# A change to a kernel

A Trainium2 kernel in raw Bass. Each change is traced through the code before it is run; then its result is given, and at the end why.

## The inputs

From the reference program:

~~~python
kernel_name = 'mk_flamingo_gated_d2_seqx_r4_66d0e7'
~~~

The reference program's inputs, by name, type and shape:

~~~text
x: float32 [16, 128, 1024]
ctx_4096: float32 [16, 128, 1024]
mask_1x1xSxS2_bk0: bool [1, 1, 128, 128]
g_xattn: float32 [2]
g_ffn: float32 [2]
L0_xattn_Wq: float32 [512, 128]
L0_xattn_Wk: float32 [512, 128]
L0_xattn_Wv: float32 [512, 128]
L0_xattn_Wo: float32 [128, 512]
L0_xattn_bo: float32 [128]
L0_xattn_g: float32 [1, 128, 1]
L0_ffn_Wb: float32 [1024, 1024]
L0_ffn_bias: float32 [1024]
L0_ffn_Wr: float32 [8, 1024]
L0_ffn_A: float32 [8, 16, 1024]
L0_ffn_Bm: float32 [8, 1024, 16]
L1_xattn_Wq: float32 [1024, 4096]
L1_xattn_Wk: float32 [1024, 1024]
L1_xattn_Wv: float32 [1024, 1024]
L1_xattn_Wo: float32 [4096, 1024]
L1_ffn_weight: float32 [1024, 1024]
L1_ffn_bias: float32 [1024]
L1_ffn_gate_w: float32 [8, 1024]
L1_ffn_in_channel_scale: float32 [8, 1024]
L1_ffn_out_channel_scale: float32 [8, 1024]
~~~

## The kernel

This version passes the check below. Parts that the changes do not touch are left out, as marked.

~~~python
from contextlib import ExitStack
import math
import numpy as np
import concourse.bass as bass
from concourse import mybir
F32 = mybir.dt.float32
F32R = mybir.dt.float32r
U8 = mybir.dt.uint8
U32 = mybir.dt.uint32
ALU = mybir.AluOpType
ACT = mybir.ActivationFunctionType
AX = mybir.AxisListType
P = 128
BANK = 512
FIRST = 1
BATCH, SEQ, DM = 16, 128, 1024
KT = DM // P
EPS = 1e-5
FLOOR = 16512
class Arena:
    def __init__(self, nc, prefix, at):
        self.nc, self.prefix, self.at, self.begins = nc, prefix, at, {}
    def __call__(self, name, shape, dt=F32, over=None):
        at = self.at if over is None else self.begins[over]
        self.begins[name] = at
        if over is None:
            self.at = at + -(-4 * math.prod(shape[1:]) // 32) * 32
        return self.nc.alloc_sbuf_tensor_at(self.prefix + name, shape, dt, offset=at)
class Stage:
# ... lines 30 to 36 stand in the diff
    VW = 4
    VC = VW * HD
# ... lines 39 to 44 stand in the diff
        sems.append(nc.alloc_semaphore(name="c_" + name))
        return sems[-1]
    cx = {"raw": [], "lo": [], "hi": []}
    for g in range(NGRP):
        cx["lo"].append(sb(f"cx{g}_lo", [P, KT, BANK], F32R))
        cx["hi"].append(sb(f"cx{g}_hi", [P, KT, BANK], F32R))
        cx["raw"].append(sb(f"cx{g}_raw", [P, KT, BANK], over=f"cx{g}_lo"))
    wk = {"lo": sb("wk_lo", [P, KT, HD], F32R), "hi": sb("wk_hi", [P, KT, HD], F32R),
          "raw": sb("wk_raw", [P, KT, HD], over="wk_lo")}
    wv = {"lo": sb("wv_lo", [P, KT, VC], F32R), "hi": sb("wv_hi", [P, KT, VC], F32R),
          "raw": sb("wv_raw", [P, KT, VC], over="wv_lo")}
    k_sb = [sb(f"k{i}", [P, 2, BANK], F32R) for i in range(2)]
    k_raw = [sb(f"k_raw{i}", [P, 2, BANK], over=f"k{i}") for i in range(2)]
    v_sb = [sb(f"v{i}", [P, 2, VC], F32R) for i in range(2)]
    rot = sb("rot", [P, BANK])
    cos, sin = sb("cos", [P, SEQ]), sb("sin", [P, SEQ])
# ... lines 61 to 66 stand in the diff
    wv_land = [sem(f"wv_land{i}") for i in range(PIECES)]
    wk_land, table_in = sem("wk_land"), sem("table_in")
    cx_hi, cx_lo_dve, cx_lo_pool = sem("cx_hi"), sem("cx_lo_dve"), sem("cx_lo_pool")
    wk_hi, wk_lo, wv_hi = sem("wk_hi"), sem("wk_lo"), sem("wv_hi")
    wv_lo_dve, wv_lo_pool = sem("wv_lo_dve"), sem("wv_lo_pool")
    made, emptied = sem("made"), sem("emptied")
    v_hi, rot_done, k_hi, k_lo = sem("v_hi"), sem("rot_done"), sem("k_hi"), sem("k_lo")
# ... lines 74 to 79 stand in the diff
        return j * (PER_J + NGRP) + PER_J + g + 1
    def v_count(j, i):
        return j * PER_J + i + 1
    def k_count(j, g):
        return j * NGRP + g + 1
    def half(j):
        return j * PER_J // BATCH
# ... lines 87 to 90 left out
    def after(engine, done, count):
        if count > 0:
            engine.wait_ge(done, count)
# ... lines 94 to 97 left out
    def low(engine, buf, view):
        return engine.tensor_tensor(view(buf["lo"]), view(buf["raw"]), view(buf["hi"]).bitcast(F32), ALU.subtract)
    sp, pool, act, dve, pe = nc.sync, nc.gpsimd, nc.scalar, nc.vector, nc.tensor
    def load_cx(b):
        sp.dma_start(tokens(b)(cx["raw"]), ctxT[b]).then_inc(cx_land[b], 16)
    def load_wv(q):
        if q > 0:
            sp.wait_ge(made, made_v(q * NKV // 2 - 1, PER_J - 1))
        src = Wv.rearrange("(k p) (q n) -> q p k n", p=P, n=VC)[q]
        for i in range(PIECES):
            sp.dma_start(piece(i)(wv["raw"]), piece(i)(src)).then_inc(wv_land[i], 16)
# ... lines 109 to 113 left out
    def store_k(j, g):
        n = k_count(j, g)
        sp.wait_ge(k_lo, n)
        sp.dma_start(k_out[g * NKV + j], k_sb[n % 2][:, :, :].bitcast(F32)).then_inc(k_store[n % 2], 16)
    def store_v(j, i):
        n, b = v_count(j, i), batch(j, i)
        first = (b // NB) * NKV + VW * half(j)
        cols = slice((b % NB) * HD, (b % NB + 1) * HD)
        sp.wait_ge(emptied, made_v(j, i))
        for m in range(2):
# ... lines 124 to 130 stand in the diff
        act.wait_ge(cx_land[b], 16)
        round_hi(cx, tokens(b)).then_inc(cx_hi, 1)
    def wv_round(q):
# ... lines 134 to 139 left out
    def v_round(j, i):
# ... lines 141 to 143 left out
        A(v_sb[n % 2][:, 0, :], bank(made_v(j, i))[:, :], ACT.Copy).then_inc(v_hi, 1)
    def k_round(j, g):
        n = k_count(j, g)
        act.wait_ge(rot_done, n)
        A(k_sb[n % 2][:, 0, :], k_raw[n % 2][:, 1, :], ACT.Copy).then_inc(k_hi, 1)
    V = nc.vector
    def cx_low_dve(b):
        dve.wait_ge(cx_hi, b + 1)
        low(V, cx, tokens(b)).then_inc(cx_lo_dve, 1)
    def wk_low(j):
        dve.wait_ge(wk_hi, j + 1)
        low(V, wk, lambda t: t[:, :, :]).then_inc(wk_lo, 1)
    def wv_low_dve(q):
        for i in range(1, PIECES, 2):
            dve.wait_ge(wv_hi, PIECES * q + i + 1)
            low(V, wv, piece(i)).then_inc(wv_lo_dve, 1)
# ... lines 160 to 164 left out
    def rotate(j, g):
        n, u = k_count(j, g), made_k(j, g)
        src, mid, r = bank(u), P // 2, rot
# ... lines 168 to 175 left out
        V.tensor_tensor(by_batch(k_raw[n % 2][:, 1, :]), by_batch(src[:, :]), w(cos, 0, P), ALU.mult)
        after(dve, rot_done, n - 1)
        V.tensor_tensor(by_batch(r[mid:P, :]), by_batch(src[0:mid, :]), w(sin, 0, mid), ALU.mult)
# ... lines 179 to 184 stand in the diff
            low(G, wv, piece(i)).then_inc(wv_lo_pool, 1)
    def cx_low(b):
        pool.wait_ge(cx_hi, b + 1)
        low(G, cx, tokens(b)).then_inc(cx_lo_pool, 1)
    def finish_k(j, g):
# ... lines 190 to 192 left out
        G.tensor_tensor(t, t, rot[:, :], ALU.add).then_inc(rot_done, 1)
# ... lines 194 to 228 left out
    def run(early):
# ... lines 230 to 232 left out
        def _(_):
# ... lines 234 to 236 left out
            G.memset(ones[:, :], 1.0).then_inc(const_pool, 1)
            G.memset(ident[:, :], 0.0).then_inc(const_pool, 1)
            pool.wait_ge(const_pool, 2)
            G.affine_select(out=ident[:, :], in_=ident[:, :], compare_op=ALU.not_equal, fill=1.0,
                            base=0, pattern=[[-1, P]], channel_multiplier=1).then_inc(const_pool, 1)
# ... lines 242 to 249 stand in the diff
                        wv_low(1)
        @block.sync
        def _(_):
# ... lines 253 to 255 left out
                load_cx(b)
            load_wk(0)
            for dst, src in ((cos, cos_t), (sin, sin_t), (m8, mask)):
# ... lines 259 to 274 stand in the diff
                sp.wait_ge(k_store[i], 16 * NKV * NGRP // 2)
                sp.wait_ge(v_store[i], 32 * NKV * PER_J // 2)
        @block.scalar
        def _(_):
            cx_round(0)
            wv_round(0)
            for b in range(1, 4):
                cx_round(b)
            wk_round(0)
# ... lines 284 to 289 stand in the diff
                    if j > 0 and i == 0:
# ... lines 291 to 296 stand in the diff
                        wv_round(1)
        @block.vector
        def _(_):
# ... lines 300 to 305 left out
            def mask_tables():
# ... lines 307 to 311 left out
                V.tensor_tensor(cos_q[:, :], cos[:, :], sees[:, :], ALU.mult).then_inc(const_dve, 1)
                V.tensor_tensor(sin_q[:, :], sin[:, :], sees[:, :], ALU.mult).then_inc(const_dve, 1)
# ... lines 314 to 335 left out
        def _(_):
            for j in range(NKV):
                if j == 1:
                    pe.wait_ge(const_dve, 1)
                    pe.wait_ge(const_pool, 3)
# ... lines 341 to 350 left out
def linear_attention_moe_stage(nc, banks, pairs, x_in, c_in, cT_in, WqT, WkT, Wv, WoT, bo, g_norm, gate_x, gate_f, WbT, bias, AT, WrT,
# ... lines 352 to 358 left out
    sb = Arena(nc, "a_", FLOOR)
    def sem(name):
        sems.append(nc.alloc_semaphore(name="a_" + name))
        return sems[-1]
# ... lines 363 to 365 left out
    raw, lo, hi = {}, {}, {}
    def split(n):
        lo[n] = sb(n + "_lo", shapes[n], F32R)
        hi[n] = sb(n + "_hi", shapes[n], F32R)
        raw[n] = sb(n + "_f", shapes[n], over=n + "_lo")
# ... lines 371 to 379 left out
    part = {n: {"hi": hi[n], "lo": lo[n]} for n in shapes}
    wq, wk, wb, cc, xn, xT = (part[n] for n in ("wq", "wk", "wb", "cc", "xn", "xT"))
# ... lines 382 to 399 left out
    gate_sb = sb("gate", [P, 1])
    tgf, tgx, gn = sb("tgf", [P, 1]), sb("tgx", [P, 1]), sb("gn", [P, 1])
    x3, x2_, x1_ = (sb(f"x{i}", [P, DM]) for i in (3, 2, 1))
# ... lines 403 to 422 left out
    LN = {n: {k: sem(f"ln_{n}_{k}") for k in ("moments", "mean", "rstd", "done")} for n in ("x", "1", "2")}
    xn_hi_done, xn_lo_done, c_hi_done, c_lo_done = (sem(n) for n in ("xn_hi", "xn_lo", "c_hi", "c_lo"))
# ... lines 425 to 439 left out
    for u, unit in enumerate(in_turn):
# ... lines 441 to 446 left out
    def after(engine, done, count):
        if count > 0:
            engine.wait_ge(done, count)
    def steps(step):
        for s in range(-1, BATCH + 3 + 1):
            step(s)
# ... lines 453 to 458 left out
    def half(i):
        return slice(i * BANK, (i + 1) * BANK)
    def quad(i):
        return slice(4 * i, 4 * i + 4)
    sp, pool, act, dve, pe = nc.sync, nc.gpsimd, nc.scalar, nc.vector, nc.tensor
    def load_x(b, early=False):
        if exists(b) and (b > 0 or early):
            after(sp, x_store[b % 4], 16 * (b // 4))
            after(sp, LN["2"]["done"], b - 3)
            sp.dma_start(x_sb[b % 4][:, :], x_in[b]).then_inc(x_land[b % 4], 16)
    def load_c(b, early=False):
# ... lines 470 to 472 left out
    def load_ct(b, early=False):
# ... lines 474 to 476 left out
    def store_x(b):
        if exists(b):
            sp.wait_ge(x2_done, b + 1)
            sp.dma_start(x_out[b], x_sb[b % 4][:, :]).then_inc(x_store[b % 4], 16)
# ... lines 481 to 494 left out
    def load_wqk():
        sp.dma_start(raw["wk"][:, :], WkT).then_inc(wqk_in, 16)
        sp.dma_start(raw["wq"][:, :], WqT).then_inc(wqk_in, 16)
    TT = nc.gpsimd.tensor_tensor
    def low(n, at=lambda t: t):
        return TT(at(lo[n]), at(raw[n]), at(hi[n]).bitcast(F32), ALU.subtract)
# ... lines 501 to 507 left out
    def rstd_x(b, early=False):
# ... lines 509 to 516 left out
    def c_lo(b, early=False):
        if exists(b) and (b > 0 or early):
            pool.wait_ge(c_hi_done, b + 1)
            low("cc", lambda t: t[:, :]).then_inc(c_lo_done, 1)
    def xn_lo(b, early=False):
        if exists(b) and (b > 0 or early):
            pool.wait_ge(xn_hi_done, b + 1)
            low("xn", lambda t: t[:, :]).then_inc(xn_lo_done, 1)
    def x_lo(b):
        if exists(b):
            pool.wait_ge(xT_hi, b + 1)
            pool.wait_ge(turned["h"], b + 1)
            low("xT", lambda t: t[:, :, :]).then_inc(xT_lo, 1)
# ... lines 530 to 549 left out
    def add_bias(b):
        if exists(b):
            pool.wait_ge(LN["1"]["done"], b + 1)
# ... lines 553 to 569 left out
    A = nc.scalar.activation
    def keep(kind, b, r, dst):
        unit = (kind, b, r)
# ... lines 573 to 636 left out
    def xn_hi(b, early=False):
# ... lines 638 to 641 left out
    def c_hi(b, early=False):
# ... lines 643 to 670 left out
    def moments_x(b, early=False):
# ... lines 672 to 674 left out
    def aggregate_x(b, early=False):
        if exists(b) and (b > 0 or early):
            aggregate("x", b)
    def normal_x(b, early=False):
# ... lines 679 to 812 left out
    def turn(kind, b, r, src):
        unit = (kind, b, r)
        if unit in bank_free:
# ... lines 816 to 922 left out
        load_x(0, early=True)
        load_vo()
        load_c(0, early=True)
        load_ct(0, early=True)
    def first_pool():
        constants()
        rstd_x(0, early=True)
    def first_low():
        wqk_low()
        xn_lo(0, early=True)
    def first_moments():
        moments_x(0, early=True)
        aggregate_x(0, early=True)
    early = {"sync": (first_loads, load_wqk),
             "act": (lambda: c_hi(0, early=True), wqk_hi_parts, lambda: xn_hi(0, early=True)),
             "dve": (first_moments, lambda: normal_x(0, early=True)),
             "pool": (first_pool, lambda: c_lo(0, early=True), first_low)}
    def run(spent, next_stage):
# ... lines 941 to 998 left out
        def _(_):
            step(-1)
            for dst, src in ((gn, g_norm), (tgx, gate_x), (gate_sb, gate_f), (bo_row, bo), (tgb, bias), (prio_sb, prio),
                             (bm, BmT)):
                sp.dma_start(dst[:, :], src).then_inc(const_in, 16)
            sp.dma_start(ar[:, :, 0:ER], AT).then_inc(const_in, 16)
            sp.dma_start(ar[:, :, ER:ER + NE], WrT).then_inc(const_in, 16)
            for k in range(KT):
                sp.dma_start(raw["wb"][:, k, :], WbT[k * P:(k + 1) * P, :]).then_inc(wb_in[k // 4], 16)
# ... lines 1008 to 1022 left out
        def _(_):
            def step(s):
                if s == 0:
                    act.wait_ge(avo_made, 1)
                    A(avo[:, :, :], blocks(p_k[:, :], H), ACT.Copy).then_inc(avo_out, 1)
                if s == 1:
                    act.wait_ge(const_in, 16 * 9)
                    A(tgx[:, :], tgx[:, :], ACT.Tanh).then_inc(gates, 1)
                    A(tgf[:, :], gate_sb[:, :], ACT.Tanh).then_inc(gates, 1)
# ... lines 1032 to 1154 left out
        def _(_):
# ... lines 1156 to 1216 left out
                n_turn(s - 2, 1)
                k_project(s + 1, 2)
            steps(step)
# ... lines 1220 to 1226 stand in the diff
    NGRP = BATCH // NB
    CAP = 30.0
    SCALE = 0.08838834764831845 / CAP
    NR = G
    NU = NB * (DM // BANK)
    HALVES = 2
    sb = Arena(nc, "g_", FLOOR)
    def sem(name):
        return nc.alloc_semaphore(name="g_" + name)
    def split(n, shape):
        lo, hi = sb(n + "_lo", shape, F32R), sb(n + "_hi", shape, F32R)
        return {"lo": lo, "hi": hi, "raw": sb(n + "_raw", shape, over=n + "_lo")}
    wq, xn = split("wq", [P, KT, G * HD]), split("xn", [P, KT, BANK])
# ... lines 1240 to 1243 left out
    rot_b, rsum = sb("rot_b", [P, BANK]), sb("rsum", [P, BANK])
    ones, ones_r = sb("ones", [P, P]), sb("ones_r", [P, P], F32R)
    wo, at = split("wo", [P, G, DM]), split("at", [P, G, BANK])
    res, tg = sb("res", [P, NB, DM]), sb("tg", [P, 1])
    k = {"hi": k_sb[:, 0, :], "lo": k_sb[:, 1, :]}
    v = {"hi": v_sb[:, 0, :], "lo": v_sb[:, 1, :]}
    wo_last = {t: wq[t][:, :, :].rearrange("p (h a) n -> p h (a n)", h=G) for t in ("raw", "hi", "lo")}
    keep, cos_q, sin_q = kept_tiles
    p_proj, p_s, p_y = banks[0:2], banks[2:4], banks[6:8]
    p_pv, p_sum = [banks[4], p_proj[1]], banks[5]
# ... lines 1254 to 1261 stand in the diff
    q_proj = sem("q_proj")
    rot_mul, rot_done, rot_hi, rot_lo = sem("rot_mul"), sem("rot_done"), sem("rot_hi"), sem("rot_lo")
    s_done, tanh_done, exp_done, masked = sem("s_done"), sem("tanh_done"), sem("exp_done"), sem("masked")
# ... lines 1265 to 1271 stand in the diff
            self.g, self.j, self.n = g, j, g * NKV + j
            self.first, self.last = first, last
            self.group_start = group_start and not first
            self.group_end = group_end and not last
            self.j_next = 0 if group_end else j + 1
            self.res_group = g - 1 if self.group_start else g
    def steps(engine, body):
        def group(g, first=False, last=False):
            body(Step(g, 0, first=first, group_start=True))
            with engine.Fori(1, NKV - 1) as j:
                body(Step(g, j))
            body(Step(g, NKV - 1, group_end=True, last=last))
        group(0, first=True)
        with engine.Fori(1, NGRP - 1) as g:
            group(g)
        group(NGRP - 1, last=True)
    def one(view, i):
        return view[bass.ds(i, 1)].rearrange("o p k n -> (o p) k n")
    def rows_of(view, i):
        return view[bass.ds(i, 1)].rearrange("o t d -> (o t) d")
    def half(name, i):
        if name == "xn":
            return lambda t: t[:, :, i * (BANK // 2):(i + 1) * (BANK // 2)]
        n = (KT if name == "wq" else G) // 2
        return lambda t: t[:, i * n:(i + 1) * n, :]
    def part(name, i, piece):
        if name == "xn":
            c = (2 * i + piece) * SEQ
            return lambda t: t[:, :, c:c + SEQ]
        n = (KT if name == "wq" else G) // 4
        m = (2 * i + piece) * n
        return lambda t: t[:, m:m + n, :]
    def bcols(b):
        return slice(b * SEQ, (b + 1) * SEQ)
    def heads(t):
        return t.rearrange("p (h t) -> p h t", h=G)
    def subtract_hi(engine, buf, view):
        return engine.tensor_tensor(view(buf["lo"]), view(buf["raw"]), view(buf["hi"]).bitcast(F32), ALU.subtract)
    sp, pool, act, dve, pe = nc.sync, nc.gpsimd, nc.scalar, nc.vector, nc.tensor
# ... lines 1311 to 1316 stand in the diff
                .then_inc(land[name][b // 2], 16)
    def load_k(n):
        sp.dma_start(k_sb[:, :, :].bitcast(F32), one(k_in, n)).then_inc(k_land, 16)
# ... lines 1320 to 1326 stand in the diff
        sp.wait_ge(y_added, FIRST + (z.n - 1) * NU + 2 * b + 2)
        sp.dma_start(rows_of(x_out, (z.g - 1) * NB + b), res[:, b, :]).then_inc(res_out[b], 16)
    def reload(z, b):
        sp.wait_ge(res_out[b], z.g * 16)
        sp.dma_start(res[:, b, :], rows_of(x_in, z.g * NB + b)).then_inc(res_in, 16)
    def body_sp(z):
        n = z.n
        if not z.last:
# ... lines 1335 to 1341 stand in the diff
            for b in range(NB - 1):
                store_res(z, b)
        if z.last:
            sp.wait_ge(s_done, FIRST + n * NB + 1)
            load_halves("wo", wo_last, one(Wo_v, z.j))
        sp.wait_ge(y_done, FIRST + n * NU)
        if not z.last:
            load_halves("wo", wo, one(Wo_v, z.j))
# ... lines 1350 to 1353 left out
        if not z.last:
            sp.wait_ge(pv_done, FIRST + n * NB + NB)
            load_v(n + 1)
        if z.group_start:
            reload(z, NB - 1)
    def xn_split(g, i):
# ... lines 1360 to 1368 stand in the diff
    def rotated(n, i):
        pool.wait_ge(rot_mul, FIRST + n * NR + i + 1)
        dst = q["raw"][:, i, :]
        nc.gpsimd.tensor_tensor(dst, dst, rot_b[:, :], ALU.add).then_inc(rot_done, 1)
# ... lines 1373 to 1385 stand in the diff
            pool.wait_ge(prob_hi, FIRST + n * NB + b + 1)
            subtract_hi(nc.gpsimd, prob[b % 2], lambda t: t[:, :]).then_inc(prob_lo, 1)
# ... lines 1388 to 1414 stand in the diff
        attn_split(3)
        if not z.last:
            for i in range(NR):
                rotated(n + 1, i)
                if i < 2:
                    wo_split(n, i, wo)
    A = nc.scalar.activation
    def round_hi(buf, view):
        return A(view(buf["hi"]), view(buf["raw"]), ACT.Copy)
    def quarters(name, buf, count, done, which):
        for m in which:
            loads = 2 if name == "xn" else 1
            act.wait_ge(land[name][m // 2], 16 * loads * count)
            round_hi(buf, part(name, m // 2, m % 2)).then_inc(done, 1)
    def rot_round(n, i):
# ... lines 1430 to 1438 stand in the diff
        n = z.n
        def softmax(b):
            e = prob[b % 2]["raw"][:, :]
            act.wait_ge(s_done, FIRST + n * NB + b + 1)
            act.wait_ge(pv_done, FIRST + n * NB + max(b - 1, 0))
            A(e, p_s[b % 2][:, :], ACT.Tanh, scale=SCALE).then_inc(tanh_done, 1)
            act.wait_ge(tanh_done, FIRST + n * NB + b + 1)
            A(e, e, ACT.Exp, scale=CAP).then_inc(exp_done, 1)
        def softmax_hi(b):
            act.wait_ge(masked, FIRST + n * NB + b + 1)
            round_hi(prob[b % 2], lambda t: t[:, :]).then_inc(prob_hi, 1)
        def attn_hi(b):
            act.wait_ge(attn_done, FIRST + n * NB + b + 1)
            round_hi(at, lambda t: t[:, :, bcols(b)]).then_inc(at_hi, 1)
        softmax(0)
# ... lines 1454 to 1460 stand in the diff
        attn_hi(0)
# ... lines 1462 to 1479 stand in the diff
        if not z.last:
            for i in range(NR):
                rot_round(n + 1, i)
                if i == 0:
                    quarters("wo", wo, n + 1, wo_hi, range(4))
    V = nc.vector
    def wo_split_dve(n, m, buf):
        dve.wait_ge(wo_hi, FIRST + n * 4 + m + 1)
        subtract_hi(V, buf, part("wo", m // 2, m % 2)).then_inc(wo_lo_dve, 1)
    def rotate(n, i):
        src = p_proj[i % 2]
        a = q["raw"][:, i, :]
        cos, sin = cos_q, sin_q
        mid = P // 2
        dve.wait_ge(q_proj, FIRST + n * NR + i + 1)
        dve.wait_ge(rot_done, FIRST + n * NR + i)
# ... lines 1496 to 1505 left out
    def first_xn_low():
        for done in (wo_lo_dve, rot_mul, y_added, masked, rsum_done, attn_done):
            dve.sem_inc(done, 1)
        for i in range(2, 4):
            dve.wait_ge(xn_hi, FIRST + i + 1)
            subtract_hi(V, xn, part("xn", i // 2, i % 2)).then_inc(xn_lo_dve, 1)
# ... lines 1512 to 1519 left out
    def body_dve(z):
# ... lines 1521 to 1525 left out
        def mask_probs(b):
            e = prob[b % 2]["raw"][:, :]
            dve.wait_ge(exp_done, FIRST + n * NB + b + 1)
            V.tensor_tensor(heads(e), heads(e), keep[:, :].rearrange("p (o t) -> p o t", o=1)
                            .to_broadcast([P, G, SEQ]), ALU.mult).then_inc(masked, 1)
# ... lines 1531 to 1536 left out
            V.tensor_tensor(at["raw"][:, :, bcols(b)], heads(p_pv[b % 2][:, :]), heads(rsum[:, :]), ALU.mult)\
# ... lines 1538 to 1557 left out
        if z.last:
            wo_split_dve(n, 3, wo_last)
        if not z.last:
            for i in range(NR):
                rotate(n + 1, i)
                if 1 <= i < 3:
                    wo_split_dve(n, i + 1, wo)
# ... lines 1565 to 1577 stand in the diff
            pe.wait_ge(rot_mul, FIRST + n * NR + max(h - 1, 0))
            projection(p_proj[h % 2], wq, slice(h * HD, (h + 1) * HD), xn, n if h == 0 else None)\
                .then_inc(q_proj, 1)
    def scores(n, b):
        if b == 0:
            pe.wait_ge(rot_lo, FIRST + (n + 1) * NR)
            pe.wait_ge(k_land, 16 * n + 16)
        pe.wait_ge(tanh_done, FIRST + n * NB + max(b - 1, 0))
        for t, (p, r) in enumerate(SPLIT):
# ... lines 1587 to 1589 left out
    def values(n, b):
        pe.wait_ge(prob_lo, FIRST + n * NB + b + 1)
# ... lines 1592 to 1601 left out
    def output(n, u, w, heads_=range(G)):
        b, half_ = u // 2, u % 2
        if heads_[0] == 0:
            if half_ == 0:
                pe.wait_ge(at_lo, FIRST + n * NB + b + 1)
            pe.wait_ge(y_added, FIRST + n * NU + max(u - 1, 0))
        for h in heads_:
            if u == 0:
                if h < 2:
                    pe.wait_ge(wo_lo, FIRST + n * 2 + h + 1)
                else:
                    pe.wait_ge(wo_lo_dve, FIRST + n * 2 + h - 1)
# ... lines 1614 to 1618 left out
    def attend(n, first=False):
        def out(u, heads_=range(G)):
            if not first:
                output(n - 1, u, wo, heads_)
        out(0)
        out(1)
        scores(n, 0)
        scores(n, 1)
        out(2)
        scores(n, 2)
        values(n, 0)
        out(3)
        out(4, range(0, 2))
        scores(n, 3)
        values(n, 1)
        out(4, range(2, G))
        out(5)
        out(6, range(0, 1))
        values(n, 2)
# ... lines 1638 to 1643 stand in the diff
        f = None
        stack = ExitStack()
        block = stack.enter_context(nc.Block())
        @block.gpsimd
        def _(_):
# ... lines 1649 to 1651 left out
            nc.gpsimd.memset(ones[:, :], 1.0).then_inc(const_pool, 1)
# ... lines 1653 to 1655 left out
            pool.wait_ge(q_proj, FIRST + NGRP * NKV * NR)
            f.early["pool"][0]()
        @block.sync
        def _(_):
            sp.dma_start(tg[:, :], gate).then_inc(const_in, 16)
            load_k(0)
            load_v(0)
            for b in range(NB):
                sp.dma_start(res[:, b, :], x_in[b]).then_inc(res_in, 16)
            steps(sp, body_sp)
            f.early["sync"][0]()
            for b in range(NB):
                sp.wait_ge(y_added, FIRST + (NGRP * NKV - 1) * NU + 2 * b + 2)
                sp.dma_start(x_out[(NGRP - 1) * NB + b], res[:, b, :]).then_inc(res_out[b], 16)
# ... lines 1670 to 1672 left out
        def _(_):
            act.wait_ge(const_in, 16)
            A(tg[:, :], tg[:, :], ACT.Tanh).then_inc(const_act, 1)
            act.wait_ge(const_pool, FIRST + 1)
            A(ones_r[:, :], ones[:, :], ACT.Copy).then_inc(const_act, 1)
# ... lines 1678 to 1682 left out
        def _(_):
            dve.wait_ge(const_act, FIRST + 1)
# ... lines 1685 to 1687 left out
            for u in range(NU):
                f.early["dve"][u]()
                add_output(NGRP * NKV - 1, u)
            f.early["dve"][NU]()
        @block.tensor
        def _(_):
            for done in (q_proj, s_done, sum_done, pv_done, y_done):
                pe.sem_inc(done, 1)
            last = NGRP * NKV - 1
            pe.wait_ge(xn_lo, FIRST + 2)
# ... lines 1698 to 1709 stand in the diff
                    pe.wait_ge(attn_done, FIRST + NGRP * NKV * NB)
                f.early["pe"][u]()
        stack.close()
        return f
    return Stage(early, run)
def sign_ffn_stage(nc, banks, x_in, gate, signW, bias, gate_wT, in_scale3, out_scale3, x_out):
    NE = 8
    NS = 3 * NE
    PAIR = 2 * SEQ
    NP = BATCH // 2
    RING = 10
    def sem(name):
        return nc.alloc_semaphore(name="f_" + name)
    sb = Arena(nc, "f_", FLOOR + 32 * 1024)
    x_sb = {i: sb(f"x{i}", [P, DM]) for i in range(3)}
    xn = [sb(f"xn{i}", [P, DM]) for i in range(2)]
# ... lines 1726 to 1739 left out
    sb = Arena(nc, "f_", FLOOR + 64 * 1024)
    xnT = [sb(f"xnT{i}", [P, KT, PAIR]) for i in range(2)]
# ... lines 1742 to 1748 left out
    sb = Arena(nc, "f_", FLOOR)
# ... lines 1750 to 1752 left out
    sb = Arena(nc, "f_", FLOOR + 166 * 1024)
# ... lines 1754 to 1769 left out
    max_done, exp_done, inv_done, rt_done, rt_hi, rt_lo = (sem(n) for n in ("max_done", "exp_done", "inv_done",
# ... lines 1771 to 1775 left out
    def after(engine, done, count):
        if count > 0:
            engine.wait_ge(done, count)
    def cols(b):
        return slice((b % 2) * SEQ, (b % 2 + 1) * SEQ)
    def half(h):
        return slice(h * BANK, (h + 1) * BANK)
    sp, pool, act, dve, pe = nc.sync, nc.gpsimd, nc.scalar, nc.vector, nc.tensor
    def load_x(b):
        sp.dma_start(x_sb[b % RING][:, :], x_in[b]).then_inc(x_land[b % RING], 16)
    def first_loads():
# ... lines 1787 to 1789 left out
        sp.dma_start(tg[:, :], gate).then_inc(gate_in, 16)
# ... lines 1791 to 1795 left out
    G = nc.gpsimd
    def rstd_of(b):
# ... lines 1798 to 1800 left out
        G.tensor_tensor(rstd[i][:, :], mv[i][:, 1:2], eps[:, :], ALU.add).then_inc(eps_added, 1)
        pool.wait_ge(eps_added, b + 1)
        G.tensor_tensor(rstd[i][:, :], rstd[i][:, :], half_neg[:, :], ALU.pow).then_inc(rstd_done, 1)
    def lo(b):
# ... lines 1805 to 1809 left out
    def add_bias(b):
        pool.wait_ge(xn_done, b + 1)
        t = x_sb[b % RING][:, :]
        G.tensor_tensor(t, t, tgb[:, :], ALU.add).then_inc(xb_done, 1)
    def first_pool():
        G.memset(eps[:, :], EPS).then_inc(consts, 1)
        G.memset(half_neg[:, :], -0.5).then_inc(consts, 1)
        G.memset(ident[:, :], 0.0).then_inc(consts, 1)
        pool.wait_ge(consts, 3)
        G.affine_select(out=ident[:, :], in_=ident[:, :], compare_op=ALU.not_equal, fill=1.0,
                        base=0, pattern=[[-1, P]], channel_multiplier=1).then_inc(consts, 1)
        G.memset(of_hi[:, :], 1.0).then_inc(masks, 1)
        G.memset(of_raw[:, :], 0.0).then_inc(masks, 1)
        pool.wait_ge(masks, 2)
        G.affine_select(out=of_hi[:, :], in_=of_hi[:, :], compare_op=ALU.is_ge, fill=-1.0,
                        base=2 * NE - 1, pattern=[[-1, 1]], channel_multiplier=-1).then_inc(masks, 1)
        G.affine_select(out=of_raw[:, :], in_=of_raw[:, :], compare_op=ALU.is_ge, fill=1.0,
                        base=2 * NE - 1, pattern=[[-1, 1]], channel_multiplier=-1).then_inc(masks, 1)
# ... lines 1828 to 1832 left out
    A = nc.scalar.activation
    def turn_out(b):
        for u in range(2):
            act.wait_ge(turned, 2 * b + u + 1)
            after(act, xs_done, 4 * (b // 2 - 2) + 4)
            A(xnT[(b // 2) % 2][:, 4 * u:4 * u + 4, cols(b)],
              p_t[u][:, :].rearrange("p (k t) -> p k t", k=4), ACT.Copy).then_inc(xnT_out, 1)
    def route_exp(b):
# ... lines 1841 to 1843 left out
        A(ex[i][:, :], p_l[i][:, 0:NE], ACT.Exp, bias=small[i][:, 0:1],
          accum_out=small[i][:, 1:2]).then_inc(exp_done, 1)
    def routing_out(b):
# ... lines 1847 to 1849 left out
        A(rT[(b // 2) % 2][:, cols(b)], p_l[b % 2][0:NS, P:2 * P], ACT.Copy).then_inc(rT_out, 1)
    def scale_out(p, u):
        act.wait_ge(out_scaled, 4 * p + u + 1)
        after(act, y_done, 4 * (p - 2) + u + 1)
        A(osc[p % 2][:, u, :], p_s[u % 2][:, :], ACT.Identity, scale=tg[:, 0:1]).then_inc(osc_out, 1)
    def round_hi(b):
# ... lines 1856 to 1858 left out
        A(xs_hi[p % 2][:, :, cols(b)], xs[:, :, cols(b)], ACT.Copy).then_inc(hi_done, 1)
    def sign(k):
        act.wait_ge(w_in[k], 16)
        A(w[:, k, :], w_raw[:, k, :], ACT.Sign).then_inc(w_done, 1)
    def first_act():
        act.wait_ge(gate_in, 16)
        A(tg[:, :], tg[:, :], ACT.Tanh).then_inc(gate_done, 1)
        act.wait_ge(scale_in, 32)
        A(sc_hi[:, :, :], sc_raw[:, :, :], ACT.Copy).then_inc(scale_hi, 1)
# ... lines 1868 to 1885 left out
    def norm(b):
# ... lines 1887 to 1890 left out
        for h in range(2):
            V.bn_stats(stats[i][:, h, :], x[:, half(h)]).then_inc(moments, 1)
# ... lines 1893 to 1908 left out
    def route_share(b):
        i = b % 2
        dve.wait_ge(exp_done, b + 1)
# ... lines 1912 to 1923 left out
    def scale(p, u):
# ... lines 1925 to 1928 left out
        V.tensor_tensor(xs[:, k, :], p_s[u % 2][:, :].rearrange("p (k t) -> p k t", k=2),
                        xnT[p % 2][:, k, :], ALU.mult).then_inc(xs_done, 1)
# ... lines 1931 to 1980 left out
    def turn_routing(b):
        pe.wait_ge(rt_hi, 2 * b + 2)
        pe.wait_ge(rt_lo, b + 1)
        pe.wait_ge(exp_done, b + 1)
# ... lines 1985 to 2037 left out
    early = {"sync": (first_loads,), "pool": (first_pool,), "act": (first_act,),
             "dve": (first_norms, first_applies, nothing, first_maxima, first_shares, first_scales, first_xs, nothing,
                     nothing),
             "pe": (nothing, first_turns, first_logits, nothing, first_routing, first_in_scales, first_out_scales, nothing)}
    def run():
# ... lines 2043 to 2045 left out
        def _(_):
# ... lines 2047 to 2050 left out
            G.tensor_scalar(tgb[:, :], tgb[:, :], tg[:, 0:1], None, ALU.mult).then_inc(bias_done, 1)
# ... lines 2052 to 2064 left out
        def _(_):
# ... lines 2066 to 2069 left out
            for b in range(BATCH):
                sp.wait_ge(added, 2 * b + 2)
                sp.dma_start(x_out[b], x_sb[b % RING][:, :]).then_inc(x_store[b % RING], 16)
# ... lines 2073 to 2188 left out
def flamingo_layers(nc, a, out):
    def scratch(name, shape):
        return nc.dram_tensor(name, shape, F32, kind="Internal").ap()
    x2 = scratch("x_after_layer0", (BATCH, SEQ, DM))
# ... lines 2193 to 2212 stand in the diff
    stack.close()
def rotary_tables(seq, d):
    inv_freq = (1.0 / 10000.0 ** (np.arange(0, d, 2, dtype=np.float32) / np.float32(d))).astype(np.float32)
    phase = inv_freq[:, None] * np.arange(seq, dtype=np.float32)[None, :]
    cos, sin = np.cos(phase), np.sin(phase)
    return np.concatenate([cos, cos]), np.concatenate([sin, -sin])
def kernel(**inputs):
# ... lines 2220 to 2224 left out
    cos, sin = rotary_tables(SEQ, P)
# ... lines 2226 to 2254 left out
~~~

## The check

Each version is built for the chip and then run in the instruction-level simulator with its race detector on. The run must end, and the outputs must be finite and agree with the reference within bounds. A version can fail by a data race, a semaphore race, a deadlock, NaN or inf, wrong values, a read of memory that it has not written, or a refusal by the build. The simulator fills memory that was never written with NaN and refuses most reads of bytes that still belong to an earlier tile.

## Change 1, to the kernel above

~~~diff
--- before.py
+++ after.py
@@ -30,7 +30,7 @@
     def __init__(self, early, run, sems=()):
         self.early, self.run, self.sems = early, run, sems
 SPLIT = (("hi", "hi"), ("hi", "lo"), ("lo", "hi"))
-def key_value_stage(nc, banks, kept_tiles, ctxT, Wk, Wv, mask, cos_t, sin_t, k_out, v_out):
+def key_value_stage(nc, banks, kept_tiles, ctxT, Wk, Wv, Wq, mask, cos_t, sin_t, k_out, v_out, wq_out):
     HD, NKV = 128, 8
     NB = BANK // SEQ
     NGRP = BATCH // NB
@@ -39,6 +39,7 @@
     PER_J = BATCH * NKV // VW // NKV
     PIECES = 4
     NPS = 4
+    QP, PW = 4 * NKV, 2 * BANK
     sb = Arena(nc, "c_", FLOOR)
     sems = []
     def sem(name):
@@ -61,6 +62,10 @@
     m8 = sb("m8", [P, SEQ // 4], U32)
     mf, empty, sees = sb("mf", [P, SEQ]), sb("empty", [P, SEQ]), sb("sees", [P, SEQ])
     ident, ones = sb("ident", [P, P]), sb("ones", [P, P])
+    qp = []
+    for i in range(2):
+        qp.append({"lo": sb(f"qp{i}_lo", [P, PW], F32R), "hi": sb(f"qp{i}_hi", [P, PW], F32R),
+                   "raw": sb(f"qp{i}_raw", [P, PW], over=f"qp{i}_lo")})
     keep, cos_q, sin_q = kept_tiles
     p_u, p_m = banks[0:NPS], banks[7]
     cx_land = [sem(f"cx_land{i}") for i in range(BATCH)]
@@ -74,6 +79,12 @@
     k_store = [sem(f"k_store{i}") for i in range(2)]
     v_store = [sem(f"v_store{i}") for i in range(2)]
     const_pool, const_dve, const_pe = sem("const_pool"), sem("const_dve"), sem("const_pe")
+    qp_land, qp_store = ([sem(f"{n}{i}") for i in range(2)] for n in ("qp_land", "qp_store"))
+    qp_hi, qp_lo = sem("qp_hi"), sem("qp_lo")
+    Wq_v = Wq.rearrange("(m a p) (j n) -> j m p a n", p=P, a=2, j=NKV)
+    def qp_at(j, unit):
+        r = 6 * (j - 1) + unit
+        return [r] if 1 <= j <= 6 and unit < 6 and r < QP else []
     def made_v(j, i):
         return j * (PER_J + NGRP) + i + 1
     def made_k(j, g):
@@ -124,7 +135,25 @@
             sp.dma_start(v_out[first:first + VW].rearrange("w p s n -> p w s n")[:, :, m, cols],
                          v_sb[n % 2][:, m, :].bitcast(F32).rearrange("p (w n) -> p w n", w=VW))\
                 .then_inc(v_store[n % 2], 16)
+    def load_qp(r):
+        if r < QP:
+            after(sp, qp_store[r % 2], 32 * (r // 2))
+            sp.dma_start(qp[r % 2]["raw"].rearrange("p (a n) -> p a n", a=2), Wq_v[r // 4, r % 4])\
+                .then_inc(qp_land[r % 2], 16)
+    def store_qp(r):
+        sp.wait_ge(qp_lo, r + 1)
+        for i, part in enumerate(("hi", "lo")):
+            sp.dma_start(wq_out[r // 4, i, :, (r % 4) * PW:(r % 4 + 1) * PW], qp[r % 2][part][:, :].bitcast(F32))\
+                .then_inc(qp_store[r % 2], 16)
+    def pass_qp(j, unit):
+        for r in qp_at(j, unit):
+            store_qp(r)
+            load_qp(r + 1)
     A = nc.scalar.activation
+    def qp_round(j, unit):
+        for r in qp_at(j, unit):
+            act.wait_ge(qp_land[r % 2], 16 * (r // 2 + 1))
+            A(qp[r % 2]["hi"][:, :], qp[r % 2]["raw"][:, :], ACT.Copy).then_inc(qp_hi, 1)
     def round_hi(buf, view):
         return A(view(buf["hi"]), view(buf["raw"]), ACT.Copy)
     def cx_round(b):
@@ -179,6 +208,10 @@
         V.tensor_tensor(by_batch(r[0:mid, :]), by_batch(src[mid:P, :]), w(sin, mid, P), ALU.mult)\
             .then_inc(emptied, 1)
     G = nc.gpsimd
+    def qp_low(j, unit):
+        for r in qp_at(j, unit):
+            pool.wait_ge(qp_hi, r + 1)
+            low(G, qp[r % 2], lambda t: t[:, :]).then_inc(qp_lo, 1)
     def wv_low(q):
         for i in range(0, PIECES, 2):
             pool.wait_ge(wv_hi, PIECES * q + i + 1)
@@ -242,8 +275,12 @@
             for j in range(NKV):
                 if j == NKV - 1:
                     early["pool"][0]()
+                for i in range(3):
+                    qp_low(j, i)
                 for g in range(NGRP):
                     finish_k(j, g)
+                    if g > 0:
+                        qp_low(j, g + 2)
                     if j == NKV - 1 and 1 <= g < 3:
                         early["pool"][g]()
                     if g == 0 and j == NKV // 2 - 1:
@@ -259,16 +296,24 @@
                 sp.dma_start(dst[:, :], src).then_inc(table_in, 16)
             for b in range(4, BATCH):
                 load_cx(b)
+            load_qp(0)
             for j in range(NKV):
                 for i in range(PER_J):
                     store_v(j, i)
+                    if i > 0:
+                        pass_qp(j, i - 1)
                 if j == NKV // 2 - 1:
                     load_wv(1)
                 for g in range(NGRP):
+                    if j == NKV - 1 and g == 0:
+                        for i in range(2):
+                            sp.wait_ge(qp_store[i], 32 * QP // 2)
                     if j == NKV - 1 and g < 2:
                         sp.wait_ge(made, made_k(j, g))
                         early["sync"][g]()
                     store_k(j, g)
+                    if g > 0:
+                        pass_qp(j, g + 2)
                 if j + 1 < NKV:
                     load_wk(j + 1)
             for i in range(2):
@@ -284,6 +329,8 @@
             for j in range(NKV):
                 for i in range(PER_J):
                     v_round(j, i)
+                    if i > 0:
+                        qp_round(j, i - 1)
                     if j == 0:
                         for b in range(3 * i + 4, 3 * i + 7):
                             cx_round(b)
@@ -291,6 +338,8 @@
                         wk_round(j)
                 for g in range(NGRP):
                     k_round(j, g)
+                    if g > 0:
+                        qp_round(j, g + 2)
                     if j == NKV - 1 and g < 3:
                         early["act"][g]()
                     if g == 0 and j == NKV // 2 - 1:
@@ -1220,7 +1269,7 @@
         stack.close()
         return g
     return Stage(early, run, sems)
-def gqa_stage(nc, banks, kept_tiles, x_in, xnT, k_in, v_in, gate, Wq, Wo, x_out):
+def gqa_stage(nc, banks, kept_tiles, x_in, xnT, k_in, v_in, gate, wq_in, Wo, x_out):
     HD, NH, NKV = 128, 32, 8
     G = NH // NKV
     NB = BANK // SEQ
@@ -1254,8 +1303,8 @@
     const_in, const_pool, const_act = sem("const_in"), sem("const_pool"), sem("const_act")
     land = {n: [sem(f"{n}_land{i}") for i in range(HALVES)] for n in ("xn", "wq", "wo")}
     k_land, v_land = sem("k_land"), sem("v_land")
-    xn_hi, wq_hi, wo_hi = (sem(n + "_hi") for n in ("xn", "wq", "wo"))
-    wo_lo, wo_lo_dve, xn_lo, wq_lo = sem("wo_lo"), sem("wo_lo_dve"), sem("xn_lo"), sem("wq_lo")
+    xn_hi, wo_hi = (sem(n + "_hi") for n in ("xn", "wo"))
+    wo_lo, wo_lo_dve, xn_lo = sem("wo_lo"), sem("wo_lo_dve"), sem("xn_lo")
     xn_lo_dve = sem("xn_lo_dve")
     res_in = sem("res_in")
     res_out = [sem(f"res_out{b}") for b in range(NB)]
@@ -1265,7 +1314,6 @@
     prob_hi, prob_lo = sem("prob_hi"), sem("prob_lo")
     sum_done, pv_done, rsum_done, attn_done = (sem(n) for n in ("sum_done", "pv_done", "rsum_done", "attn_done"))
     at_hi, at_lo, y_done, y_added = sem("at_hi"), sem("at_lo"), sem("y_done"), sem("y_added")
-    Wq_v = Wq.rearrange("(k p) (j n) -> j p k n", p=P, j=NKV)
     Wo_v = Wo.rearrange("(j g p) n -> j p g n", p=P, j=NKV)
     class Step:
         def __init__(self, g, j, first=False, group_start=False, group_end=False, last=False):
@@ -1311,6 +1359,12 @@
     def load_halves(name, buf, src):
         for i in range(HALVES):
             sp.dma_start(half(name, i)(buf["raw"]), half(name, i)(src)).then_inc(land[name][i], 16)
+    def load_wq(j):
+        for i in range(HALVES):
+            for s, part in enumerate(("hi", "lo")):
+                src = wq_in[:, s].rearrange("j p (k n) -> j p k n", k=KT)
+                sp.dma_start(half("wq", i)(wq[part]).bitcast(F32), half("wq", i)(one(src, j)))\
+                    .then_inc(land["wq"][i], 16)
     def load_acts(name, buf, src, g):
         for b in range(NB):
             sp.dma_start(buf["raw"][:, :, bcols(b)], one(src, g * NB + b))\
@@ -1320,7 +1374,7 @@
     def load_v(n):
         sp.dma_start(v_sb[:, :, :].bitcast(F32), one(v_in, n)).then_inc(v_land, 16)
     def first_wq():
-        load_halves("wq", wq, one(Wq_v, 0))
+        load_wq(0)
     def first_xn():
         load_acts("xn", xn, xnT, 0)
     def store_res(z, b):
@@ -1335,7 +1389,7 @@
             sp.wait_ge(q_proj, FIRST + n * NR + NR)
             if z.group_end:
                 load_acts("xn", xn, xnT, z.g + 1)
-            load_halves("wq", wq, one(Wq_v, z.j_next))
+            load_wq(z.j_next)
             sp.wait_ge(s_done, FIRST + n * NB + NB)
             load_k(n + 1)
         if z.group_start:
@@ -1360,9 +1414,6 @@
         for m in range(2):
             pool.wait_ge(xn_hi, FIRST + g * 4 + 2 * i + m + 1)
             subtract_hi(nc.gpsimd, xn, part("xn", i, m)).then_inc(xn_lo, 1)
-    def wq_split(n, m):
-        pool.wait_ge(wq_hi, FIRST + n * 4 + m + 1)
-        subtract_hi(nc.gpsimd, wq, part("wq", m // 2, m % 2)).then_inc(wq_lo, 1)
     def wo_split(n, m, buf):
         pool.wait_ge(wo_hi, FIRST + n * 4 + m + 1)
         subtract_hi(nc.gpsimd, buf, part("wo", m // 2, m % 2)).then_inc(wo_lo, 1)
@@ -1373,13 +1424,10 @@
         pool.wait_ge(rot_hi, FIRST + n * NR + i + 1)
         subtract_hi(nc.gpsimd, q, lambda t: t[:, i, :]).then_inc(rot_lo, 1)
     def first_pool():
-        for done in (const_pool, xn_lo, wo_lo, rot_done, rot_lo, prob_lo, at_lo, wq_lo):
+        for done in (const_pool, xn_lo, wo_lo, rot_done, rot_lo, prob_lo, at_lo):
             pool.sem_inc(done, 1)
-        wq_split(0, 0)
     def first_low():
         xn_split(0, 0)
-        for m in range(1, 4):
-            wq_split(0, m)
     def body_pool(z):
         n = z.n
         def prob_split(b):
@@ -1388,27 +1436,17 @@
         def attn_split(b):
             pool.wait_ge(at_hi, FIRST + n * NB + b + 1)
             subtract_hi(nc.gpsimd, at, lambda t: t[:, :, bcols(b)]).then_inc(at_lo, 1)
-        early = not z.last and not z.group_end
         prob_split(0)
         prob_split(1)
         attn_split(0)
         prob_split(2)
-        if early:
-            wq_split(n + 1, 0)
-            wq_split(n + 1, 1)
         if z.group_end:
             xn_split(z.g + 1, 0)
         attn_split(1)
         prob_split(3)
         if z.group_end:
             xn_split(z.g + 1, 1)
-        if early:
-            wq_split(n + 1, 2)
-            wq_split(n + 1, 3)
         attn_split(2)
-        if z.group_end:
-            for m in range(4):
-                wq_split(n + 1, m)
         if z.last:
             for m in range(2):
                 wo_split(n, m, wo_last)
@@ -1430,9 +1468,8 @@
         act.wait_ge(rot_done, FIRST + n * NR + i + 1)
         round_hi(q, lambda t: t[:, i, :]).then_inc(rot_hi, 1)
     def first_act():
-        for done in (const_act, xn_hi, wq_hi, wo_hi, rot_hi, tanh_done, exp_done, prob_hi, at_hi):
+        for done in (const_act, xn_hi, wo_hi, rot_hi, tanh_done, exp_done, prob_hi, at_hi):
             act.sem_inc(done, 1)
-        quarters("wq", wq, 1, wq_hi, range(4))
     def first_xn_hi():
         quarters("xn", xn, 1, xn_hi, range(4))
     def body_act(z):
@@ -1454,7 +1491,6 @@
         softmax(1)
         softmax_hi(0)
         softmax_hi(1)
-        early = not z.last and not z.group_end
         softmax(2)
         if z.group_end:
             quarters("xn", xn, z.g + 2, xn_hi, (0, 1))
@@ -1462,18 +1498,10 @@
         softmax_hi(2)
         if z.group_end:
             quarters("xn", xn, z.g + 2, xn_hi, (2, 3))
-        if early:
-            quarters("wq", wq, n + 2, wq_hi, (0,))
         softmax(3)
-        if early:
-            quarters("wq", wq, n + 2, wq_hi, (1,))
         attn_hi(1)
         softmax_hi(3)
-        if early:
-            quarters("wq", wq, n + 2, wq_hi, (2, 3))
         attn_hi(2)
-        if z.group_end:
-            quarters("wq", wq, n + 2, wq_hi, range(4))
         if z.last:
             quarters("wo", wo_last, n + 1, wo_hi, range(4))
         attn_hi(3)
@@ -1565,13 +1593,15 @@
     M, T = nc.tensor.matmul, nc.tensor.transpose
     def projection(bank, w, cols, x, fresh=None):
         for i in range(KT):
-            if fresh is not None and i % 2 == 0:
-                pe.wait_ge(wq_lo, FIRST + 4 * fresh + i // 2 + 1)
+            if fresh is not None and i % (KT // HALVES) == 0:
+                pe.wait_ge(land["wq"][i * HALVES // KT], 32 * fresh + 32)
             for t, (a, b) in enumerate(SPLIT):
                 mm = M(bank[:, :], w[a][:, i, cols], x[b][:, i, :],
                        start=(i == 0 and t == 0), stop=(i == KT - 1 and t == 2))
         return mm
-    def project(n):
+    def project(n, new_group=None):
+        if new_group is not None:
+            pe.wait_ge(xn_lo, FIRST + 2 + 4 * new_group)
         for h in range(G):
             if h == 1:
                 pe.wait_ge(attn_done, FIRST + n * NB)
@@ -1638,6 +1668,10 @@
         out(6, range(1, G))
         out(7)
         values(n, 3)
+    def body_pe(z):
+        attend(z.n, first=z.first)
+        if not z.last:
+            project(z.n + 1, z.g + 1 if z.group_end else None)
     early = {"sync": (first_wq, first_xn), "act": (first_act, first_xn_hi), "pool": (first_pool, first_low),
              "dve": (first_xn_low,)}
     def run(spent, next_stage):
@@ -1698,12 +1732,7 @@
             pe.wait_ge(xn_lo_dve, 2)
             project(0)
             pe.wait_ge(const_act, FIRST + 2)
-            attend(0, first=True)
-            project(1)
-            with pe.Fori(1, last) as n:
-                attend(n)
-                project(n + 1)
-            attend(last)
+            steps(pe, body_pe)
             for u in range(NU):
                 output(last, u, wo_last)
                 if u == 1:
@@ -2193,20 +2222,21 @@
     x3 = scratch("x_after_attention", (BATCH, SEQ, DM))
     xnT = scratch("xn_turned", (BATCH, P, KT, SEQ))
     k_split, v_split = scratch("keys_split", (32, P, 2, BANK)), scratch("values_split", (32, P, 2, BANK))
+    wq_split = scratch("query_weights_split", (8, 2, P, KT * BANK))
     stack = ExitStack()
     pairs = [stack.enter_context(nc.psum_tensor(f"pair{i}", [P, 2 * BANK], F32)) for i in range(4)]
     banks = [pair[:, i * BANK:(i + 1) * BANK] for pair in pairs for i in range(2)]
     top = Arena(nc, "t_", FLOOR + 206 * 1024)
     kept_tiles = [top(n, [P, SEQ]) for n in ("keep", "cos_q", "sin_q")]
-    kv_sems, run_kv = key_value_stage(nc, banks, kept_tiles, a["ctxT"], a["L1_Wk"], a["L1_Wv"], a["mask"], a["cos"],
-                                      a["sin"], k_split, v_split)
+    kv_sems, run_kv = key_value_stage(nc, banks, kept_tiles, a["ctxT"], a["L1_Wk"], a["L1_Wv"], a["L1_Wq"],
+                                      a["mask"], a["cos"], a["sin"], k_split, v_split, wq_split)
     first = linear_attention_moe_stage(nc, banks, pairs, a["x"], a["ctx"], a["ctxT"], a["L0_WqT"], a["L0_WkT"],
                                        a["L0_Wv"], a["L0_WoT"], a["L0_bo"], a["L0_g"], a["gate_x0"], a["gate_f0"],
                                        a["L0_WbT"], a["L0_bias"], a["L0_AT"], a["L0_WrT"], a["L0_BmT"], a["prio"], x2,
                                        xnT)
     run_kv(first.early)
     second = first.run(kv_sems, lambda: gqa_stage(nc, banks, kept_tiles, x2, xnT, k_split, v_split, a["gate_x1"],
-                                                  a["L1_Wq"], a["L1_Wo"], x3))
+                                                  wq_split, a["L1_Wo"], x3))
     third = second.run(first.sems, lambda: sign_ffn_stage(nc, banks, x3, a["gate_f1"], a["L1_signT"], a["L1_bias"],
                                                           a["L1_gateT"], a["L1_in_scale3"], a["L1_out_scale3"], out))
     third.run()
~~~

### Trace

1. The hunks in order.
- The kv signature gains `Wq` and `wq_out`. New constants are `QP`=32 and `PW`=1024. `qp` is two ring buffers: `lo`, `hi`, and `raw` over `lo`.
- New semaphores are `qp_land`, `qp_store`, `qp_hi`, `qp_lo`. `qp_at` maps (j, unit) to a piece r.
- SP gets `load_qp`, `store_qp`, `pass_qp`. ACT gets `qp_round` and Pool gets `qp_low`, both placed inside the j loops. SP also waits on `qp_store` at j=7, g=0.
- In gqa, `load_wq` fills `wq` hi and lo from DRAM. `wq_split`, the `wq` quarters, `wq_hi` and `wq_lo` go. PE waits on `land["wq"]`, adds an `xn_lo` wait, and runs through `steps(pe, body_pe)`.
- The top level adds DRAM tensor `query_weights_split`.

2. SBUF in bytes. cx is 4×2×16384=131072, wk 8192, wv 32768, k 8192, v 8192, rot 2048, cos and sin 1024, m8 128, the three mask tiles 1536, ident and ones 1024. The sum is 194176. The `qp` tiles add 4×4096=16384, giving 210560. With FLOOR 16512 the end is 227072. `top` starts at 16512+210944=227456, so 384 bytes remain. The kept tiles end at 228992, inside 229376.

3. Do the pieces cover `Wq`? r=6(j-1)+unit gives j=1: 0..5, j=2: 6..11, up to j=6: 30, 31; larger r are dropped. Each of 0..31 appears once. `Wq_v[r // 4, r % 4]` has shape [128, 2, 512] with row block k=2m+a. The store goes to columns m·1024+a·512+n, and `"j p (k n) -> j p k n"` reads k·512+n. The layouts agree, and all 8×4 slices of both parts are written.

4. Ring reuse. `load_qp(2)` waits `qp_store[0]` ≥ 32, the two stores of r=0. `load_qp(31)` waits `qp_store[1]` ≥ 480, which is 15 rounds on that slot. The next pair on a slot is issued only after that, so no partial count from later DMAs can satisfy the wait. ACT waits `qp_land` 16·(r//2+1), so its write of `hi` follows the old stores. Pool waits `qp_hi`, so overwriting `raw` by `lo` follows ACT's read. SP waits `qp_lo` before storing. Closed in both directions. Pool touches SBUF only.

5. Can the four queues block? At j=1, Pool enters `qp_low(1,0)` and waits for ACT's round after `v_round(1,1)`. ACT needs load 0, issued before the loop. SP reaches `store_qp(0)` after `store_v(1,1)`, then issues load 1, which ACT needs only after `v_round(1,2)`. Pool's `qp_low(1,2)` needs ACT after `v_round(1,3)`; none of the printed v waits depends on `finish_k(1,0)`. Unit 3: load 3 is issued after `store_v(1,3)`, and ACT wants it after `k_round(1,1)`. Unit 4: SP issues load 4 after `store_k(1,1)` and `store_qp(3)`; Pool's part follows `finish_k(1,1)`, and ACT wants it after `k_round(1,2)`. Unit 5 goes the same way, then `load_wk(2)`, which ACT needs at i=0 of j=2. At j=3, `load_wv(1)` comes after `pass_qp(3,2)`, and ACT's `wv_round(1)` comes at g=0, before `qp_round(3,3)`. Each wait points to earlier work; no cycle in the printed lines.

6. The handover at j=7. Pieces 30 and 31 are stored at j=6, units 0 and 1. SP waits 32·16=512 on each `qp_store` before `early["sync"][0]`, so early loads come after all reads of `qp`. ACT's `c_hi` and DVE's `first_moments` consume those loads and inherit the order. Pool's `early["pool"][0]`, however, runs `constants()` at the start of j=7. Does it write into 194176..210560 while stores 30 and 31 still read? No printed wait orders Pool after those stores. The Trainium skill's DMA page says completion is not FIFO per issuing engine. The offsets of the `a_` constants are in left-out lines, so an overlap cannot be shown.

7. Does the query weight data reach DRAM before it is read? The `wq_out` stores are waited at j=7 by SP, and `first_wq` is issued by SP in the following stage. Ordered. The DMAs use `bitcast(F32)` on the SBUF side, so no cast arises, and the values were rounded by ACT and Pool before storing.

8. `first_wq` now also writes `wq_hi`, at offset 16..32 KiB of the `g_` arena; formerly ACT wrote it later. Whether `a_` tiles there are dead for SP at that point depends on the left-out run lines of the linear stage. Undecided, a second exposure.

9. Steady state in gqa. SP waits `q_proj` ≥ FIRST+4n+4, so `project(n)` has finished reading both parts before `load_wq(z.j_next)`. Each half receives 2×16=32 per step. PE waits `land["wq"][0]` at i=0 and `[1]` at i=4 for 32n+32: n=0 gives 32, n=31 gives 1024. Only h=0 waits; later heads follow in PE order. At `z.last`, `wo_last` overwrites `wq` after `s_done`, which follows `project(31)`.

10. The removed `wq_lo` wait also carried `xn` readiness. `xn_lo` gets 2 from Pool for group 0 (DVE covers the rest through `xn_lo_dve`) and 4 for each later group. PE's new wait is FIRST+2+4·new_group: group 1 gives FIRST+6, group 3 FIRST+14. Pool had waited `xn_hi`, so hi is covered too. Removing ACT's `wq` rounding removes only waits for landing, and the new PE wait replaces them.

11. PE's loop: `steps` yields n = 0, 1..6, 7 per group, 32 in total. `project(z.n + 1, ...)` is skipped at last. The sequence matches the old one, with `first=z.first` only at n=0. The `xn` reload at group end is issued before `load_wq`; Pool's `xn_split` needs only step n work, which PE has issued in `attend(n)`. No deadlock. The seeds for the removed semaphores are dropped in both lists, and no printed use remains.

12. Weighing. Arithmetic, layout, counts and order close. The riskiest access in view is the PE read of DMA-written `wq`, closed by `pe.wait_ge(land["wq"][i * HALVES // KT], 32 * fresh + 32)`. Steps 6 and 8 leave a possible data race that depends on unseen addresses. The forecast is a pass, with a race the main alternative.

Verdict before the run: it passes the check (chance of passing: 62 in 100).

### Result

The version passed the check. It also gave the right result on a Trainium2 chip.

## Why change 1 passed

A near version failed with a data race:

~~~text
RaceCondition: Single-core race (core 0)
READ(g_xn_lo_3080) without proper synchronization with prior op WRITE(g_xn_lo_3080) which is Pool instruction #631, but this READ is only synchronized with Pool instructions through #630.
Prior Instruction I-14475 :  PL TensorTensor wait:S[g_xn_hi]>=8 out=[dt.float32r@g_xn_lo_3080_set+256:[[4096, 128], [512, 8], [1, 128]]] in=[dt.float32@g_xn_raw_3082_set+256:[[4096, 128], [512, 8], [1, 128]], dt.float32@g_xn_hi_3081_set+256:[[4096, 128], [512, 8], [1, 128]]] op=AluOpType.subtract  update:S[g_xn_lo]++1
[cut]
~~~

From that version to this one:

~~~diff
--- before.py
+++ after.py
@@ -1600,5 +1600,7 @@
                        start=(i == 0 and t == 0), stop=(i == KT - 1 and t == 2))
         return mm
-    def project(n):
+    def project(n, new_group=None):
+        if new_group is not None:
+            pe.wait_ge(xn_lo, FIRST + 2 + 4 * new_group)
         for h in range(G):
             if h == 1:
@@ -1667,4 +1669,8 @@
         out(7)
         values(n, 3)
+    def body_pe(z):
+        attend(z.n, first=z.first)
+        if not z.last:
+            project(z.n + 1, z.g + 1 if z.group_end else None)
     early = {"sync": (first_wq, first_xn), "act": (first_act, first_xn_hi), "pool": (first_pool, first_low),
              "dve": (first_xn_low,)}
@@ -1727,10 +1733,5 @@
             project(0)
             pe.wait_ge(const_act, FIRST + 2)
-            attend(0, first=True)
-            project(1)
-            with pe.Fori(1, last) as n:
-                attend(n)
-                project(n + 1)
-            attend(last)
+            steps(pe, body_pe)
             for u in range(NU):
                 output(last, u, wo_last)
~~~

The new `load_wq` makes Pool's `wq_split` unnecessary, but that block did a second job. At a group end Pool ran it after both `xn_split` calls. The old `pe.wait_ge(wq_lo, ...)` therefore also showed PE that the new group's `xn` low parts were written. The wait on `land["wq"]` shows that the DMA landed, not that Pool wrote those low parts.

The order is now kept by `pe.wait_ge(xn_lo, FIRST + 2 + 4 * new_group)`. With seed 1, Pool adds 2 for group 0 and 4 for each later group, so `xn_lo` is 7 for group 1, which is what PE asks for. `body_pe` and `steps` supply the group index that a flat `Fori(1, last)` did not.

The near version lacks these lines. Its message names the Pool write that waits `g_xn_hi` >= 8 at offset 256: `xn_split(1, 1)` with m=0, since 1+4+2+0+1=8. The reader is likely a PE matmul of `project(n + 1)`. It was synchronized through Pool #630, likely `prob_split(3)`, which stands directly before that write and whose `prob_lo` PE awaits in `values(n, 3)`. The rule, from the message and code: a read on another engine, with no barrier between, needs a wait that covers its own writer, and a wait on earlier Pool work does not.

The trace in hindsight. The forecast was right. Step 10 decided it: it saw that the removed `wq_lo` wait "also carried `xn` readiness" and counted FIRST+6 for group 1 and FIRST+14 for group 3, both of which recount. Step 12 named the DMA-written `wq` as the riskiest access, while the near run failed at `xn_lo`, which step 10 had closed.

Steps 6 and 8 rested on left-out addresses and run lines. The simulator pass settles that its detector saw no race there. It does not show whether the tiles overlap or which line orders them. The chip gave the right result as well.

To carry over. When a removed compute step also removes a semaphore wait, list every earlier write on that engine's queue that the wait covered, and check that the consumer still waits for each one, with the count recomputed for the first, second and last group.
